# A change to a kernel

A Trainium2 kernel in raw Bass. Each change is traced through the code before it is run; then its result is given, and at the end why.

## The inputs

The reference program's inputs, by name, type and shape:

~~~text
x: float32 [50000, 256]
src: int32 [62500]
dst: int32 [62500]
L0_gnn_Wq: float32 [256, 256]
L0_gnn_bq: float32 [256]
L0_gnn_Wk: float32 [256, 256]
L0_gnn_bk: float32 [256]
L0_gnn_Wv: float32 [256, 256]
L0_gnn_bv: float32 [256]
L0_gnn_Wo: float32 [256, 256]
L0_gnn_bo: float32 [256]
L0_ffn_attention_mask: float32 [8, 1, 1, 64]
L0_ffn_wr: float32 [256, 1]
L0_ffn_br: float32 [1]
L0_ffn_w1: float32 [256, 1024]
L0_ffn_b1: float32 [1024]
L0_ffn_w2: float32 [1024, 256]
L0_ffn_b2: float32 [256]
~~~

## The kernel

This version passes the check below. Parts that the changes do not touch are left out, as marked.

~~~python
import concourse.bass as bass
from concourse import mybir
from concourse.alu_op_type import AluOpType as ALU
from contextlib import ExitStack
f32 = mybir.dt.float32
bf16 = mybir.dt.bfloat16
i32 = mybir.dt.int32
i16 = mybir.dt.int16
f16 = mybir.dt.float16
u16 = mybir.dt.uint16
ACT = mybir.ActivationFunctionType
AX = mybir.AxisListType.X
IDX = bass.IndirectOffsetOnAxis
ds = bass.ds
P = 128
D = 256
HEADS = 8
HD = D // HEADS
HID = 4 * D
EPS = 1e-5
BIG = 1e30
NONE = 65535
FAR = 70000.0
WS = 32.0
def gnn_ffn_kernel(nc, x, src, dst, Wq, bq, Wk, bk, Wv, bv, Wo, bo, wr, br, w1, b1, w2, b2, out):
    N = x.shape[0]
    E = src.shape[0]
    T = N // P
    REST = N - P * T
    G = 3
    NGRP = T // G
    assert T % (2 * G) == 0 and 0 < REST and REST % 16 == 0
    TC = T + G
    LO = 512
    HI = (N + LO - 1) // LO
    EP = 125
    EC = E // EP
    assert E == EP * EC and EC % 20 == 0
    JC = (-(-E // P) + 7) // 8 * 8
    JB = JC // 4
    assert JB <= P and JC <= 512
    LBASE = P
    LLEN = JC * P + 2 * P
    KK = max(1, N // 2) - 1
    FG = 4
    NFG = -(-KK // (FG * P))
    FC = NFG * FG
    KT = D // P
    HT = HID // P
    SCALE = HD ** -0.5
    qkv_t = nc.dram_tensor("qkv_t", [N, 3 * D], f32, kind="Internal").ap()
    attn_t = nc.dram_tensor("attn_t", [N, D], f32, kind="Internal").ap()
    cnt_t = nc.dram_tensor("cnt_t", [HI * LO, 1], f32, kind="Internal").ap()
    seen_t = nc.dram_tensor("seen_t", [HI * LO, 1], f32, kind="Internal").ap()
    lists = [nc.dram_tensor(f"list_{k}", [LLEN, 2], i32, kind="Internal").ap() for k in range(2)]
    reset_t = nc.dram_tensor("reset_t", [JC, P], f32, kind="Internal").ap()
    norm_t = nc.dram_tensor("norm_t", [N, 4], f32, kind="Internal").ap()
    def grouped(table, w):
        return table[0:P * T, :].rearrange("(p t) c -> p t c", t=T)
    with ExitStack() as ctx:
        def sb(name, shape, dt=f32):
            return ctx.enter_context(nc.sbuf_tensor(name, shape, dt))
        def sem(name):
            return ctx.enter_context(nc.semaphore(name))
        def pair(name):
            return [sem(f"{name}{u}") for u in range(2)]
# ... lines 67 to 77 left out
        iota = sb("iota", [P, LO], i16)
        digits = sb("digits", [P, 16])
# ... lines 80 to 82 left out
        zeros_b = sb("zeros_b", [P, LO], bf16)
        before = sb("before", [P, P])
# ... lines 85 to 89 left out
        SPACE = 18432
# ... lines 91 to 107 left out
        def early(*shape, dt=f32, each=1):
            return in_space("early", shape, dt, each)
        def late(*shape, dt=f32, each=1):
            return in_space("late", shape, dt, each)
        bank = [ctx.enter_context(nc.psum_tensor(f"qkv_ps{k}", [P, 1024], f32)) for k in range(2)]
        bank2 = [ctx.enter_context(nc.psum_tensor(f"ps{k}", [P, 512], f32)) for k in range(4)]
        qkv_ps = bank
        tp_ps = bank2[0:2]
        sort_ps = bank2[2:4]
# ... lines 117 to 124 left out
        lo_f = early(EP, EC)
        hi_f = early(EP, EC)
        oh_hi = early(EP, 4, P, dt=bf16, each=2)
        oh_lo = early(EP, 4, LO, dt=bf16, each=2)
        cnt_s = early(HI, LO)
        W = max(EC, JC)
# ... lines 131 to 137 left out
        base = sb("base", [P, 1])
# ... lines 139 to 244 left out
        spent = qkv[:, :, :, :].rearrange("p a b c -> p (a b c)")
        fz, fo = (spent[:, k * 2 * FG * D:(k + 1) * 2 * FG * D].rearrange("p (u c d) -> p u c d", u=2, c=FG)
                  for k in range(2))
        fzt = ends[:, :, :].rearrange("p a c -> p (a c)")[:, 0:2 * KT * FG * P].bitcast(f16)\
            .rearrange("p (u s k n) -> p u s k n", u=2, s=2, k=KT)
        up_ps = [*half[0:2], *[b[:, :] for b in sort_ps]]
        fy = late(P, 2, D)
        consts = sem("consts")
        aside = sem("aside")
        iota_ready = sem("iota_ready")
        edges_in = sem("edges_in")
        wqkv_in = sem("wqkv_in")
        wqkv_hi = sem("wqkv_hi")
        wqkv_lo = sem("wqkv_lo")
        late_in = sem("late_in")
        prefilled = sem("prefilled")
        hist_oh = sem("hist_oh")
        hist_free = sem("hist_free")
        hist_done = sem("hist_done")
        cnt_ready = sem("cnt_ready")
        cnt_stored = sem("cnt_stored")
        sort_oh = sem("sort_oh")
# ... lines 267 to 279 left out
        a_sd = sem("a_sd")
        a_h = sem("a_h")
        a_tp = sem("a_tp")
        a_hi = sem("a_hi")
# ... lines 284 to 323 left out
        ch_oh = sem("ch_oh")
        ch_free = sem("ch_free")
        ch_done = sem("ch_done")
        ch_ready = sem("ch_ready")
# ... lines 328 to 333 left out
        f_zh = sem("f_zh")
        f_zt = sem("f_zt")
        f_m1 = sem("f_m1")
        f_g = sem("f_g")
        f_h = sem("f_h")
        f_m2 = sem("f_m2")
        f_y = sem("f_y")
        f_o = sem("f_o")
        f_sc = pair("f_sc")
        cuts = [0, NGRP // 2 * 34 // 65, NGRP // 2 * 43 // 65, NGRP // 2 * 52 // 65]
        block = ctx.enter_context(nc.Block())
        @block.sync
        def _(sp):
            for k, s in enumerate((*a_stored, *b_stored)):
                sp.dma_start(opened[:, k, :], x[0:16, 0:16]).then_inc(s, 16)
            for k, e in enumerate((src, dst)):
                sp.dma_start(edge[:, k, :], e.rearrange("(p c) -> p c", c=EC)).then_inc(edges_in, 16)
            for k, w in enumerate((Wq, Wk, Wv)):
                sp.dma_start(wqkv_f[:, :, k * D:(k + 1) * D],
                             w.rearrange("(k p) n -> p k n", p=P)).then_inc(wqkv_in, 16)
            for k, b in enumerate((bq, bk, bv)):
                sp.dma_start(bqkv[:, k * D:(k + 1) * D],
                             b.rearrange("(a n) -> a n", a=1).partition_broadcast(P)).then_inc(wqkv_in, 16)
            sp.wait_ge(consts, 1)
            for l in lists:
                sp.dma_start(l.rearrange("(p c) k -> p (c k)", p=P), none[:, :]).then_inc(prefilled, 16)
            sp.dma_start(seen_t.rearrange("(p c) k -> p (c k)", p=HI), zeros[0:HI, :]).then_inc(prefilled, 16)
            def load_x(g, i, u, tail=False):
                if tail:
                    sp.dma_start(xg[0:REST, u, 0, :], x[P * T:N, :]).then_inc(ax_in[u], 16)
                else:
                    sp.dma_start(xg[:, u, :, :],
                                 grouped(x, D)[:, ds(g * G, G), :]).then_inc(ax_in[u], 16)
            def store_qkv(g, u, tail=False):
                if tail:
                    sp.dma_start(qkv_t[P * T:N, :], qkv[0:REST, u, 0, :]).then_inc(a_stored[u], 16)
                    sp.dma_start(attn_t[P * T:N, :], qkv[0:REST, u, 0, 2 * D:]).then_inc(a_stored[u], 16)
                else:
                    sp.dma_start(grouped(qkv_t, 3 * D)[:, ds(g * G, G), :], qkv[:, u, :, :])\
                      .then_inc(a_stored[u], 16)
                    sp.dma_start(grouped(attn_t, D)[:, ds(g * G, G), :], qkv[:, u, :, 2 * D:])\
                      .then_inc(a_stored[u], 16)
            def a_group(i, u, tail_next=False, load=True):
                g = 2 * i + u
                if load:
                    sp.wait_ge(a_h, g + 1)
                    load_x(g + 2, i, u, tail_next)
                sp.wait_ge(a_ev, 3 * g + 5)
                store_qkv(g, u)
            def a_loop(lo, hi):
                with sp.Fori(lo, hi) as i:
                    for u in range(2):
                        a_group(i, u)
            def load_list(k, p):
                sp.wait_ge(scattered, p)
                sp.dma_start(lst[:, :, :],
                             lists[k][LBASE:LBASE + JC * P, :].rearrange("(b j e) k -> j b (e k)", b=4, e=P))\
                  .then_inc(list_in, 16)
            load_x(0, 0, 0)
            load_x(1, 0, 1)
            sp.wait_ge(cnt_ready, 1)
            sp.dma_start(cnt_t.rearrange("(p c) k -> p (c k)", p=HI), cnt_s[:, :]).then_inc(cnt_stored, 16)
            a_loop(cuts[0], cuts[1])
            load_list(0, 1)
            a_loop(cuts[1], cuts[2])
            load_list(1, 2)
            a_loop(cuts[2], cuts[3])
            load_list(0, 3)
            a_loop(cuts[3], NGRP // 2 - 1)
            a_group(NGRP // 2 - 1, 0, tail_next=True)
            a_group(NGRP // 2 - 1, 1, load=False)
            sp.wait_ge(a_ev, 3 * NGRP + 3)
            store_qkv(NGRP, 0, tail=True)
            load_list(1, 4)
            for k, o in enumerate((-1, 1)):
                sp.dma_start(near[:, k, :, :],
                             lists[1][LBASE + o:LBASE + o + JC * P, :]
                             .rearrange("(b j e) k -> j b (e k)", b=4, e=P)).then_inc(list_in, 16)
            sp.wait_ge(reset_ready, 1)
            sp.dma_start(reset_t.rearrange("(b j) e -> j b e", b=4), reset_s[:, :, :])\
# ... lines 414 to 416 left out
            rows_of = lists[1].rearrange("(j e) k -> j (e k)", e=P)
            with sp.Fori(0, groups * 4) as i:
                for u in range(2):
                    sp.wait_ge(e_out[u], i + 1)
                    sp.dma_start(row_bc[:, u, :, :].rearrange("p e k -> p (e k)"),
                                 rows_of[ds(i * 2 + (u + 1), 1), :].partition_broadcast(P))\
                      .then_inc(e_row_in[u], 16)
                    sp.dma_start(reset_bc[:, u, :],
                                 reset_t[ds(i * 2 + u, 1), :].partition_broadcast(HEADS))\
                      .then_inc(e_row_in[u], 16)
            sp.wait_ge(e_end, 1)
            for k, (t, s) in enumerate(((cnt_t, cnt_n), (seen_t, seen_n))):
                sp.dma_start(s[:, 0:T], t[0:P * T, :].rearrange("(p t) c -> p (t c)", t=T))\
                  .then_inc(has_in, 16)
                sp.dma_start(s[0:REST, T:T + 1], t[P * T:N, :]).then_inc(has_in, 16)
            def load_b(g, u, tail=False, first=False):
                if not first:
                    sp.wait_ge(b_tp, 3 * g - 3)
                if tail:
                    sp.dma_start(ag[0:REST, u, 0, :], attn_t[P * T:N, :]).then_inc(b_in[u], 16)
                else:
                    sp.dma_start(ag[:, u, :, :], grouped(attn_t, D)[:, ds(g * G, G), :]).then_inc(b_in[u], 16)
                if not first:
                    sp.wait_ge(b_xb, g - 1)
                if tail:
                    sp.dma_start(xg[0:REST, u, 0, :], x[P * T:N, :]).then_inc(b_xin[u], 16)
                else:
                    sp.dma_start(xg[:, u, :, :], grouped(x, D)[:, ds(g * G, G), :]).then_inc(b_xin[u], 16)
            for u in range(2):
                load_b(u, u, first=True)
            with sp.Fori(0, NGRP // 2 - 1) as i:
                for u in range(2):
                    load_b(i * 2 + (u + 2), u)
            load_b(NGRP, 0, tail=True)
            sp.wait_ge(norm_ready, 1)
            sp.dma_start(grouped(norm_t, 4), norm_s[:, 0:T, :]).then_inc(norm_stored, 16)
            sp.dma_start(norm_t[P * T:N, :], norm_s[0:REST, T, :]).then_inc(norm_stored, 16)
        @block.gpsimd
        def _(pool):
            for k, s in enumerate((*sum(scat, []), *e_sc, *f_sc)):
                pool.dma_start(opened[:, 4 + k, :], x[0:16, 0:16]).then_inc(s, 16)
            table_end = pool.to_reg(N - 1)
            list_end = pool.to_reg(LLEN - 1)
            def alone():
                pool.sem_inc(aside, 1)
            pool.iota(iota[:, :], [[1, LO]], base=0, channel_multiplier=0).then_inc(iota_ready, 1)
            pool.memset(ones_b[:, :], 1.0)
            pool.memset(zeros_b[:, :], 0.0)
            pool.memset(zeros[:, :], 0.0)
            pool.memset(ones[:, :], 1.0)
            pool.memset(eps[:, :], EPS)
            pool.memset(none[:, :], NONE)
            pool.memset(ident[:, :], 0.0)
            pool.memset(from_here[:, :], -1.0)
            pool.memset(before[:, :], 1.0)
            pool.iota(digits[:, :], [[1, 16]], base=0, channel_multiplier=0,
                      allow_small_or_imprecise_dtypes=True)
            for k in range(16):
                pool.memset(bits[:, k:k + 1], float(1 << (15 - k)))
            pool.iota(node[:, 0:T], [[1, T]], base=0, channel_multiplier=T)
            pool.iota(node[:, T:TC], [[0, G]], base=P * T, channel_multiplier=1)
            pool.drain()
            pool.affine_select(out=ident[:, :], in_=ident[:, :], compare_op=ALU.not_equal, fill=1.0,
                               base=0, pattern=[[-1, P]], channel_multiplier=1)
            pool.affine_select(out=from_here[:, :], in_=from_here[:, :], compare_op=ALU.is_ge, fill=0.0,
                               base=0, pattern=[[-1, P]], channel_multiplier=1)
            pool.affine_select(out=before[:, :], in_=before[:, :], compare_op=ALU.is_gt, fill=0.0,
                               base=0, pattern=[[1, P]], channel_multiplier=-1)
            for t in (ends, rows_in, cntg, fn, cnt_n, seen_n):
                pool.memset(t[:], 0.0)
            pool.iota(pcol[:, :], [[0, 1]], base=0, channel_multiplier=1,
                      allow_small_or_imprecise_dtypes=True)
            pool.affine_select(out=live[:, :], in_=ones[:, 0:1], compare_op=ALU.is_gt, fill=0.0,
                               base=REST, pattern=[[0, 1]], channel_multiplier=-1)
            pool.drain().then_inc(consts, 1)
            pool.wait_ge(prefilled, 48)
            pool.wait_ge(pos_ready, 1)
            def scatter_block(k, u, start, width, n, count, target):
                pool.wait_ge(scat[k][u], count + 16)
                pool.tensor_copy(idx_blk[0:n, u, 0:width], pos_i[0:n, ds(start, width)])
                pool.tensor_copy(pay_blk[0:n, u, 0:width, :], pay[0:n, ds(start, width), :])
                pool.drain()
                for c in range(width):
                    pool.indirect_dma_start(target, IDX(ap=idx_blk[0:n, u, c:c + 1], axis=0),
                                            pay_blk[0:n, u, c, :], None,
                                            bounds_check=list_end, oob_is_err=False)\
                        .then_inc(scat[k][u], 16)
# ... lines 504 to 506 left out
            for u in range(2):
                pool.wait_ge(scat[0][u], EC // 20 * 160 + 16)
            pool.sem_inc(scattered, 1)
            pool.wait_ge(groups_ready, 1)
# ... lines 511 to 519 left out
            def gather(j, u):
                pool.tensor_copy(gidx[:, u, :], idx_all[:, ds(j, 1), :].rearrange("p a k -> p (a k)"))
                pool.drain()
                for t, k, dest in ((qkv_t, 0, rowg[:, u, :]), (qkv_t, 1, colg[:, u, :]),
                                   (cnt_t, 0, cntg[:, u, :])):
                    pool.indirect_dma_start(dest, None, t, IDX(ap=gidx[:, u, k:k + 1], axis=0),
                                            bounds_check=table_end, oob_is_err=False)\
                        .then_inc(e_in[u], 16)
# ... lines 528 to 549 left out
            def b_group(i, u):
                g = 2 * i + u
                pool.wait_ge(b_xin[u], 16 * i + 16)
                pool.wait_ge(b_x1, g + 1)
                pool.tensor_tensor(xb[:, u, :, :], xg[:, u, :, :],
                                   bos[:, :].unsqueeze(1).to_broadcast([P, G, D]), ALU.add)\
                    .then_inc(b_xb, 1)
# ... lines 557 to 561 left out
            def f_gather(g, i, u):
                pool.wait_ge(f_sc[u], i * (FG * 16) + 16)
                alone()
                pool.tensor_copy(fidx[:, u, :], chosen[:, ds(g * FG, FG)])
                pool.drain()
                for c in range(FG):
                    for t, dest in ((out, fu[:, u, c, :]), (norm_t, fn[:, u, c, :])):
                        pool.indirect_dma_start(dest, None, t, IDX(ap=fidx[:, u, c:c + 1], axis=0),
                                                bounds_check=table_end, oob_is_err=False)\
                            .then_inc(f_in[u], 16)
            def f_scatter(g, u):
                pool.wait_ge(f_o, g + 1)
                alone()
                for c in range(FG):
                    pool.indirect_dma_start(out, IDX(ap=fidx[:, u, c:c + 1], axis=0),
                                            fo[:, u, c, :], None,
                                            bounds_check=table_end, oob_is_err=False)\
                        .then_inc(f_sc[u], 16)
# ... lines 580 to 598 left out
        def _(act):
            act.dma_start(wo[:, :, :], Wo.rearrange("(k p) n -> p k n", p=P)).then_inc(late_in, 16)
            act.dma_start(b1s[:, :], b1.rearrange("(k p) -> p k", p=P),
                          allow_slow_non_contiguous=True).then_inc(late_in, 16)
            act.dma_start(brs[:, :], br.rearrange("(a n) -> a n", a=1).partition_broadcast(P))\
                .then_inc(late_in, 16)
# ... lines 605 to 610 left out
            act.sem_inc(b_at, 3)
            act.wait_ge(consts, 1)
            act.wait_ge(wqkv_in, 96)
            act.activation(wqkv[:, 0, :, :], wqkv_f[:, :, :], ACT.Copy, scale=WS).then_inc(wqkv_hi, 1)
            def a_high(g, u, k):
                act.wait_ge(a_tp, 3 * g + k + 1)
                act.activation(ht2[:, u, 0, k, :], tp_ps[(u * G + k) % 2][:, 0:D], ACT.Copy)\
                    .then_inc(a_hi, 1)
            def a_dev(g, u):
                act.wait_ge(a_var, g + 1)
                act.activation(sd[:, u, :], mv[:, u, :, 1], ACT.Sqrt, bias=eps[:, 0:1]).then_inc(a_sd, 1)
            def a_group(g, u, ahead=True):
                a_high(g + 1, 1 - u, 0)
                if ahead:
                    a_dev(g + 2, u)
                a_high(g + 1, 1 - u, 1)
                a_high(g + 1, 1 - u, 2)
# ... lines 628 to 654 left out
            def b_dev(g, u):
                act.wait_ge(b_var, g + 1)
                act.activation(sd[:, u, :], mv[:, u, :, 1], ACT.Sqrt, bias=eps[:, 0:1]).then_inc(b_sd, 1)
            def b_ht(g, u):
                for k in range(G):
                    act.wait_ge(b_tp, 3 * g + k + 1)
                    act.activation(ht[:, u, k, :], b_tp_ps[k][:, 0:D], ACT.Copy).then_inc(b_at, 1)
            def b_sum(g, i, u, tail=False):
                act.wait_ge(b_gain, g + 1)
                act.wait_ge(b_stored[u], 16 * i + 16)
# ... lines 665 to 690 left out
            def f_trans(g, u):
                for c in range(FG):
                    act.wait_ge(f_tp, FG * g + c + 1)
                    act.activation(fzt[:, u, 0, :, c * P:(c + 1) * P],
                                   tp_ps[c % 2][:, 0:D].rearrange("p (k n) -> p k n", k=KT), ACT.Copy)\
                        .then_inc(f_zh, 1)
            def f_gelu(g, u):
                for k in range(HT):
                    act.wait_ge(f_m1, HT * g + k + 1)
                    for dest in (fh[:, u, 0, k, :], up_ps[k % 4]):
                        last = act.activation(dest, up_ps[k % 4], ACT.Gelu_apprx_tanh,
                                              bias=b1s[:, k:k + 1], scale=1 / WS)
                    last.then_inc(f_g, 1)
            f_trans(0, 0)
            r = (NFG - 1) // 2
            with act.Fori(0, r) as i:
                for u in range(2):
                    f_gelu(i * 2 + u, u)
                    f_trans(i * 2 + (u + 1), 1 - u)
            f_gelu(2 * r, 0)
            if NFG % 2 == 0:
                f_trans(NFG - 1, 1)
                f_gelu(NFG - 1, 1)
        @block.tensor
        def _(pe):
            pe.wait_ge(consts, 1)
            hist = sort_ps[0][:, 0:LO]
            pe.sem_inc(hist_free, 4)
            pe.sem_inc(ch_free, 4)
            pe.matmul(hist, zeros_b[0:EP, 0:P], zeros_b[0:EP, :], start=True, stop=False)
            with pe.Fori(0, EC // 4) as i:
                for k in range(4):
                    pe.wait_ge(hist_oh, i * 4 + k + 1)
                    pe.matmul(hist, oh_hi[:, k, :], oh_lo[:, k, :], start=False, stop=False)\
                        .then_inc(hist_free, 1)
            pe.matmul(hist, zeros_b[0:EP, 0:P], zeros_b[0:EP, :], start=False, stop=True)\
                .then_inc(hist_done, 1)
            def rank_pass(k, n, w):
                with pe.Fori(0, 16) as d:
                    pe.wait_ge(sort_oh, d + (16 * k + 1))
                    pe.matmul(sort_ps[0][0:n, 0:w], from_here[0:n, 0:n], onehot[0:n, 0:w],
                              start=True, stop=True)
                    pe.matmul(sort_ps[1][0:n, 0:w], ones_b[0:n, 0:n], onehot[0:n, 0:w],
                              start=True, stop=True).then_inc(sort_mm, 1)
            def turn_list(k, parts):
                pe.wait_ge(list_f, k)
                for s, dest in parts:
                    for b in range(4):
                        last = pe.transpose(dest[:, b * JB:(b + 1) * JB], s[:, b, :], ident[0:JB, 0:JB])
                last.then_inc(list_t, 1)
            def split_product(ps, terms):
                steps = [(a, b, k) for k in terms for a, b in ((0, 0), (0, 1), (1, 0))]
                for n, (a, b, (lhs, rhs)) in enumerate(steps):
                    last = pe.matmul(ps, lhs(a), rhs(b), start=(n == 0), stop=(n == len(steps) - 1))
                return last
            def a_trans(g, u, k):
                n = u * G + k
                if k == 0:
                    pe.wait_ge(a_h, g + 1)
                pe.wait_ge(a_ht, 3 * g + k + 1)
                for c in range(KT):
                    last = pe.transpose(tp_ps[n % 2][:, c * P:(c + 1) * P],
                                        h[:, u, k, c * P:(c + 1) * P], ident[:, :])
                last.then_inc(a_tp, 1)
            def a_proj(g, u, k):
                pe.wait_ge(a_ht, 3 * g + k + 3)
                pe.wait_ge(a_ev, 3 * g + k + 1)
                ps = qkv_ps[(u * G + k) % 2]
                for a, b in ((0, 2 * D), (2 * D, 3 * D)):
                    last = split_product(ps[:, a:b],
                                         [(lambda s, c=c: ht2[:, u, s, k, c * P:(c + 1) * P],
                                           lambda s, c=c: wqkv[:, s, c, a:b]) for c in range(KT)])
                last.then_inc(a_mm, 1)
            def a_group(i, u):
                g = 2 * i + u
                for k in range(G):
                    a_proj(g, u, k)
                    a_trans(g + 1, 1 - u, k)
            def a_loop(lo, hi):
                with pe.Fori(lo, hi) as i:
                    for u in range(2):
                        a_group(i, u)
            rank_pass(0, EP, EC)
            for k in range(G):
                a_trans(0, 0, k)
            pe.wait_ge(wqkv_lo, 1)
            a_loop(cuts[0], cuts[1])
            for p, (lo, hi) in enumerate(((cuts[1], cuts[2]), (cuts[2], cuts[3]), (cuts[3], NGRP // 2))):
                turn_list(p + 1, ((lst_f[:, 0], sort_ps[0]), (lst_f[:, 1], sort_ps[1])))
                rank_pass(p + 1, P, JC)
                a_loop(lo, hi)
            for k in range(G):
                a_proj(NGRP, 0, k)
            turn_list(4, ((lst_f[:, 0], sort_ps[0]), (lst_f[:, 1], sort_ps[1]),
                          (near_f[:, 0], tp_ps[0]), (near_f[:, 1], tp_ps[1])))
            pe.wait_ge(groups_ready, 1)
            groups = pe.value_load(groups_i[0:1, 0:1], min_val=1, max_val=JC // 8)
            pe.wait_ge(cols_ready, 1)
            with pe.Fori(0, groups * 4) as i:
                for u in range(2):
                    c = i * 2 + u
# ... lines 792 to 794 left out
                    pe.matmul(half[3][:, 0:2 * HEADS + D], carrym[:, :], state[:, 1 - u, :],
                              start=True, stop=True)
                    pe.wait_ge(e_run, c + 1)
                    pe.sem_inc(aside, 1)
                    pe.transpose(half[1][:, 0:HEADS], run[:, u, :], ident[0:HEADS, 0:HEADS])\
                        .then_inc(e_rt, 1)
                    pe.wait_ge(e_runt, c + 1)
                    pe.matmul(half[2][:, 0:HEADS], lastm[:, :], runt[:, :], start=True, stop=True)\
                        .then_inc(e_max, 1)
                    pe.wait_ge(e_pv, c + 1)
                    pe.matmul(tp_ps[0][:, 0:D + HEADS], same[:, :], pv[:, :], start=True, stop=True)\
                        .then_inc(e_sum, 1)
            def b_trans(g, i, u, k):
                if k == 0:
                    pe.wait_ge(b_in[u], 16 * i + 16)
                pe.wait_ge(b_at, 3 * g + k + 1)
                for c in range(KT):
                    last = pe.transpose(b_tp_ps[k][:, c * P:(c + 1) * P],
                                        ag[:, u, k, c * P:(c + 1) * P], ident[:, :])
                last.then_inc(b_tp, 1)
            def b_proj(g, u, k):
                pe.wait_ge(b_at, 3 * g + k + 4)
                pe.wait_ge(b_x1t, 3 * g + k + 1)
                for c in range(KT):
                    last = pe.matmul(half[k][:, 0:D], ht[:, u, k, c * P:(c + 1) * P], wo[:, c, :],
                                     start=(c == 0), stop=(c == KT - 1))
                last.then_inc(b_mm, 1)
# ... lines 822 to 845 left out
            def list_column(k, wait, **flags):
                pe.wait_ge(ch_oh, wait)
                for s in range(2):
                    last = pe.matmul(sort_ps[s][:, 0:FC], oh_slot[:, k, s, :], oh_col[:, k, :], **flags)
                last.then_inc(ch_free, 1)
            for s in range(2):
                pe.matmul(sort_ps[s][:, 0:FC], zeros_b[:, 0:P], zeros_b[:, 0:FC], start=True, stop=False)
# ... lines 853 to 859 left out
            def f_trans(g, u):
                pe.wait_ge(f_z, g + 1)
                for c in range(FG):
                    pe.wait_ge(f_zt, FG * g + c + 1)
                    for k in range(KT):
                        last = pe.transpose(tp_ps[c % 2][:, k * P:(k + 1) * P],
                                            fz[:, u, c, k * P:(k + 1) * P], ident[:, :])
                    last.then_inc(f_tp, 1)
            def f_up(g, u):
                pe.wait_ge(f_zt, FG * g + FG + 2)
                for k in range(HT):
                    pe.wait_ge(f_h, HT * g + k + 1)
                    split_product(up_ps[k % 4],
                                  [(lambda s, c=c: w1s[:, s, c, k * P:(k + 1) * P],
                                    lambda s, c=c: fzt[:, u, s, c, :]) for c in range(KT)])\
                        .then_inc(f_m1, 1)
            def f_down(g, u, c):
                pe.wait_ge(f_y, FG * g + c + 1)
                split_product(half[2 + c % 2][:, 0:D],
                              [(lambda s, k=k: fh[:, u, s, k, c * P:(c + 1) * P],
                                lambda s, k=k: w2s[:, s, k, :]) for k in range(HT)]).then_inc(f_m2, 1)
            def f_group(g, u, ahead=True):
                f_up(g, u)
                pe.wait_ge(f_h, HT * g + HT + 4)
                f_down(g, u, 0)
                f_down(g, u, 1)
                if ahead:
                    f_trans(g + 1, 1 - u)
                f_down(g, u, 2)
                f_down(g, u, 3)
# ... lines 890 to 899 left out
        def _(dve):
            for s in (a_ht, a_ev, b_x1, f_y, f_zt):
                dve.sem_inc(s, 2)
            dve.sem_inc(b_x1t, 3)
            dve.sem_inc(f_h, 4)
            for s in e_out:
                dve.sem_inc(s, 1)
            dve.memset(state[:], 0.0)
            dve.memset(run[:], -BIG)
# ... lines 909 to 912 left out
            dve.tensor_copy(edge_f[:, :, :], edge[:, :, :])
            dve.tensor_scalar(lo_i[:, :], edge[:, 0, :], LO - 1, None, ALU.bitwise_and)
            dve.tensor_scalar(hi_i[:, :], edge[:, 0, :], LO.bit_length() - 1, None, ALU.logical_shift_right)
            for k in range(2):
                dve.tensor_copy(pay[0:EP, 0:EC, k], edge[:, k, :])
            dve.drain()
            dve.tensor_tensor(is_self[:, :], edge_f[:, 0, :], edge_f[:, 1, :], ALU.is_equal)
            dve.tensor_copy(lo_f[:, :], lo_i[:, :])
            dve.tensor_copy(hi_f[:, :], hi_i[:, :])
            dve.drain()
            dve.scalar_tensor_tensor(lo_f[:, :], lo_f[:, :], 1.0, is_self[:, :], ALU.add, ALU.mult)
            dve.drain()
            dve.tensor_scalar(lo_f[:, :], lo_f[:, :], -1.0, None, ALU.add)
            dve.drain()
            dve.wait_ge(iota_ready, 1)
            with dve.Fori(0, EC // 4) as i:
                for k in range(4):
                    dve.wait_ge(hist_free, i * 4 + k + 1)
                    dve.tensor_scalar(oh_hi[:, k, :], iota[0:EP, 0:P], hi_f[:, ds(i * 4 + k, 1)], None,
                                      ALU.is_equal)
                    dve.tensor_scalar(oh_lo[:, k, :], iota[0:EP, :], lo_f[:, ds(i * 4 + k, 1)], None,
                                      ALU.is_equal).then_inc(hist_oh, 1)
            dve.wait_ge(hist_done, 1)
            dve.tensor_copy(cnt_s[:, :], sort_ps[0][0:HI, 0:LO]).then_inc(cnt_ready, 1)
            def rank_pass(k, n, w):
                dve.memset(base[:, :], float(LBASE))
                dve.memset(pos[0:n, 0:w], FAR)
                dve.drain()
                with dve.Fori(0, 16) as d:
                    dve.tensor_scalar(onehot[0:n, 0:w], digit[0:n, 0:w], digits[0:n, ds(d, 1)], None,
                                      ALU.is_equal).then_inc(sort_oh, 1)
                    dve.wait_ge(sort_mm, d + (16 * k + 1))
                    dve.tensor_tensor_scan(upto[0:n, 0:w], sort_ps[1][0:n, 0:w], zeros[0:n, 0:w],
                                           base[0:n, 0:1], ALU.add, ALU.add)
                    dve.drain()
                    dve.tensor_tensor(place[0:n, 0:w], upto[0:n, 0:w], sort_ps[0][0:n, 0:w], ALU.add)
                    dve.tensor_copy(base[0:n, :], upto[0:n, w - 1:w])
                    dve.drain()
                    dve.copy_predicated(pos[0:n, 0:w], onehot[0:n, 0:w].bitcast(u16), place[0:n, 0:w])
                    dve.drain()
                dve.tensor_copy(pos_i[0:n, 0:w], pos[0:n, 0:w]).then_inc(pos_ready, 1)
            def list_floats(k):
                dve.wait_ge(list_in, 16 * k + (32 if k == 4 else 0))
                for s in range(2):
                    dve.tensor_copy(lst_f[:, s, :, :],
                                    lst[:, :, :].rearrange("j b (e k) -> j b e k", k=2)[:, :, :, s])
                    if k == 4:
                        dve.tensor_copy(near_f[:, s, :, :],
                                        near[:, s, :, :].rearrange("j b (e k) -> j b e k", k=2)[:, :, :, 0])
                dve.drain().then_inc(list_f, 1)
                dve.wait_ge(list_t, k)
            def list_pass(k):
                list_floats(k)
                dve.tensor_copy(row_i[:, :], sort_ps[0][:, 0:JC])
                dve.tensor_copy(pay[:, 0:JC, 0], sort_ps[0][:, 0:JC])
                dve.tensor_copy(pay[:, 0:JC, 1], sort_ps[1][:, 0:JC])
                dve.drain()
                dve.tensor_scalar(digit_i[:, 0:JC], row_i[:, :], 4 * k, 15, ALU.logical_shift_right,
                                  ALU.bitwise_and)
                dve.drain()
                dve.tensor_copy(digit[:, 0:JC], digit_i[:, 0:JC])
                dve.drain()
                rank_pass(k, P, JC)
            dve.tensor_scalar(digit_i[0:EP, 0:EC], edge[:, 0, :], 15, None, ALU.bitwise_and)
            dve.drain()
            dve.scalar_tensor_tensor(digit[0:EP, 0:EC], is_self[:, :], 16.0, digit_i[0:EP, 0:EC],
                                     ALU.mult, ALU.add)
            dve.drain()
            rank_pass(0, EP, EC)
            dve.tensor_scalar(groups_f[0:1, :], base[0:1, :], -float(LBASE), 1.0, ALU.add, ALU.max)
            dve.drain()
            dve.tensor_scalar(groups_i[0:1, :], groups_f[0:1, :], 8.0 * P - 1, None, ALU.add)
            dve.drain()
            dve.tensor_scalar(groups_i[0:1, :], groups_i[0:1, :], (8 * P).bit_length() - 1, None,
                              ALU.logical_shift_right).then_inc(groups_ready, 1)
            def a_stats(g, i, u):
                dve.wait_ge(ax_in[u], 16 * i + 16)
                for k in range(G):
                    dve.bn_stats(stats[:, u, k, :], xg[:, u, k, :])
                dve.drain()
                for k in range(G):
                    last = dve.bn_aggr(mv[:, u, k, :], stats[:, u, k, :])
                last.then_inc(a_var, 1)
            def a_norm(g, u):
                dve.wait_ge(a_sd, g + 1)
                dve.reciprocal(rs[:, u, :], sd[:, u, :])
                dve.drain()
                for k in range(G):
                    last = dve.tensor_scalar(h[:, u, k, :], xg[:, u, k, :], mv[:, u, k, 0:1],
                                             rs[:, u, k:k + 1], ALU.subtract, ALU.mult)
                last.then_inc(a_h, 1)
            def a_low(g, u, k):
                dve.wait_ge(a_hi, 3 * g + k + 1)
                dve.tensor_tensor(ht2[:, u, 1, k, :], tp_ps[(u * G + k) % 2][:, 0:D], ht2[:, u, 0, k, :],
                                  ALU.subtract).then_inc(a_ht, 1)
            def a_evac(g, u, k):
                dve.wait_ge(a_mm, 3 * g + k + 1)
                dve.scalar_tensor_tensor(qkv[:, u, k, :], qkv_ps[(u * G + k) % 2][:, 0:3 * D], 1 / WS,
                                         bqkv[:, :], ALU.mult, ALU.add).then_inc(a_ev, 1)
            def a_group(i, u, ahead=True):
                g = 2 * i + u
                dve.wait_ge(a_stored[u], 32 * i + 16)
                a_evac(g, u, 0)
                if ahead:
                    a_stats(g + 2, i + 1, u)
                a_low(g + 1, 1 - u, 0)
                a_evac(g, u, 1)
                a_low(g + 1, 1 - u, 1)
                if ahead:
                    a_norm(g + 2, u)
                a_evac(g, u, 2)
                a_low(g + 1, 1 - u, 2)
            def a_loop(lo, hi):
                with dve.Fori(lo, hi) as i:
                    for u in range(2):
                        a_group(i, u)
            dve.wait_ge(wqkv_hi, 1)
            dve.scalar_tensor_tensor(wqkv[:, 1, :, :], wqkv_f[:, :, :], WS, wqkv[:, 0, :, :],
                                     ALU.mult, ALU.subtract).then_inc(wqkv_lo, 1)
            dve.wait_ge(consts, 1)
            for u in range(2):
                a_stats(u, 0, u)
                a_norm(u, u)
            for k in range(G):
                a_low(0, 0, k)
            a_loop(cuts[0], cuts[1])
            list_pass(1)
            a_loop(cuts[1], cuts[2])
            list_pass(2)
            a_loop(cuts[2], cuts[3])
            list_pass(3)
            a_loop(cuts[3], NGRP // 2 - 1)
            a_group(NGRP // 2 - 1, 0)
            a_group(NGRP // 2 - 1, 1, ahead=False)
            dve.wait_ge(a_stored[0], 32 * (NGRP // 2) + 16)
            for k in range(G):
                a_evac(NGRP, 0, k)
            list_floats(4)
            row_ps, col_ps, prev_ps, next_ps = [b[:, 0:JC] for b in (*sort_ps, *tp_ps)]
            dve.tensor_copy(col_row[:, 0:JC], row_ps)
            dve.tensor_copy(col_next[:, 0:JC], next_ps)
# ... lines 1054 to 1058 left out
            dve.tensor_tensor(col_last[:, 0:JC], col_row[:, 0:JC], col_next[:, 0:JC], ALU.not_equal)
            dve.tensor_tensor(col_next[:, 0:JC], col_row[:, 0:JC], col_next[:, 0:JC], ALU.is_equal)
            dve.drain()
            dve.scalar_tensor_tensor(col_next[:, 0:JC], col_next[:, 0:JC], FAR, col_row[:, 0:JC],
# ... lines 1063 to 1071 left out
            def heads(t):
                return t.rearrange("p (h d) -> p h d", h=HEADS)
            def over_heads(t):
                return t.unsqueeze(2).to_broadcast([P, HEADS, HD])
# ... lines 1076 to 1141 left out
            def b_x(g, u):
                dve.wait_ge(b_xb, g + 1)
                dve.wait_ge(b_u, g + 1)
                for k in range(G):
                    dve.wait_ge(b_mm, 3 * g + k + 1)
                    last = dve.scalar_tensor_tensor(x1[:, u, k, :], half[k][:, 0:D],
                                                    has[:, ds(g * G + k, 1)], xb[:, u, k, :],
                                                    ALU.mult, ALU.add)
                    last.then_inc(b_x1t, 1)
            def b_stats(u):
                for k in range(G):
                    dve.bn_stats(stats[:, u, k, :], x1[:, u, k, :])
            def b_aggr(u):
                for k in range(G):
                    last = dve.bn_aggr(mv[:, u, k, :], stats[:, u, k, :])
                last.then_inc(b_var, 1)
            def b_step(g, u, ahead=True):
                if ahead:
                    b_x(g + 1, 1 - u)
# ... lines 1161 to 1248 left out
            def summed(n, column):
                dve.tensor_copy(cntc[:, :], column)
                dve.drain().then_inc(t_cnt, 1)
                dve.wait_ge(t_sum, n + 1)
                return half[1][:, 0:1]
# ... lines 1254 to 1291 left out
            def list_column(k, t, free):
                dve.wait_ge(ch_free, free)
                for s in range(2):
                    dve.tensor_scalar(oh_slot[:, k, s, :], iota[:, 0:P], slot_f[:, 0, t], node_f[:, s, t],
                                      ALU.is_equal, ALU.mult)
                dve.tensor_scalar(oh_col[:, k, :], iota[:, 0:FC], slot_f[:, 1, t], None, ALU.is_equal)\
                    .then_inc(ch_oh, 1)
# ... lines 1299 to 1312 left out
            def f_norm(g, i, u):
                dve.wait_ge(f_in[u], 2 * FG * 16 * (i + 1))
                for c in range(FG):
                    last = dve.tensor_scalar(fz[:, u, c, :], fu[:, u, c, :], fn[:, u, c, 0:1],
                                             fn[:, u, c, 1:2], ALU.mult, ALU.add)
                last.then_inc(f_z, 1)
            def f_zlow(g, u):
                for c in range(FG):
                    dve.wait_ge(f_zh, FG * g + c + 1)
                    dve.tensor_tensor(fzt[:, u, 1, :, c * P:(c + 1) * P],
                                      tp_ps[c % 2][:, 0:D].rearrange("p (k n) -> p k n", k=KT),
                                      fzt[:, u, 0, :, c * P:(c + 1) * P], ALU.subtract).then_inc(f_zt, 1)
            def f_hlow(g, u):
                for k in range(HT):
                    dve.wait_ge(f_g, HT * g + k + 1)
                    dve.tensor_tensor(fh[:, u, 1, k, :], up_ps[k % 4], fh[:, u, 0, k, :], ALU.subtract)\
                        .then_inc(f_h, 1)
            def f_out(g, i, u, c):
                if c == 0:
                    dve.wait_ge(f_sc[u], FG * 16 * i + 16)
                dve.wait_ge(f_m2, FG * g + c + 1)
                dve.scalar_tensor_tensor(fy[:, c % 2, :], half[2 + c % 2][:, 0:D], 1 / WS, b2s[:, :],
                                         ALU.mult, ALU.add).then_inc(f_y, 1)
                dve.drain()
                last = dve.scalar_tensor_tensor(fo[:, u, c, :], fy[:, c % 2, :], fn[:, u, c, 2:3],
                                                fu[:, u, c, :], ALU.mult, ALU.add)
                if c == FG - 1:
                    last.then_inc(f_o, 1)
            def f_group(g, i, u, ahead=True):
                f_hlow(g, u)
                if ahead:
                    f_norm(g + 1, i + u, 1 - u)
                f_out(g, i, u, 0)
                f_out(g, i, u, 1)
                if ahead:
                    f_zlow(g + 1, 1 - u)
                f_out(g, i, u, 2)
                f_out(g, i, u, 3)
# ... lines 1351 to 1359 left out
_INS = ["x", "src", "dst", "L0_gnn_Wq", "L0_gnn_bq", "L0_gnn_Wk", "L0_gnn_bk", "L0_gnn_Wv", "L0_gnn_bv",
        "L0_gnn_Wo", "L0_gnn_bo", "L0_ffn_wr", "L0_ffn_br", "L0_ffn_w1", "L0_ffn_b1", "L0_ffn_w2",
        "L0_ffn_b2"]
def kernel(**inputs):
# ... lines 1364 to 1368 left out
    for name in _INS:
        a = np.ascontiguousarray(inputs[name])
        arrays[f"in_{name}"] = a
        args.append(nc.dram_tensor(f"in_{name}", a.shape, mybir.dt.from_np(a.dtype),
                                   kind="ExternalInput").ap())
    shape = arrays["in_x"].shape
    out = nc.dram_tensor("out", shape, f32, kind="ExternalOutput").ap()
# ... lines 1376 to 1379 left out
~~~

## The check

Each version is built for the chip and then run in the instruction-level simulator with its race detector on. The run must end, and the outputs must be finite and agree with the reference within bounds. A version can fail by a data race, a semaphore race, a deadlock, NaN or inf, wrong values, a read of memory that it has not written, or a refusal by the build. The simulator fills memory that was never written with NaN and refuses most reads of bytes that still belong to an earlier tile.

## Change 1, to the kernel above

~~~diff
--- before.py
+++ after.py
@@ -251,7 +251,6 @@
         fy = late(P, 2, D)
         consts = sem("consts")
         aside = sem("aside")
-        iota_ready = sem("iota_ready")
         edges_in = sem("edges_in")
         wqkv_in = sem("wqkv_in")
         wqkv_hi = sem("wqkv_hi")
@@ -340,7 +339,7 @@
         f_y = sem("f_y")
         f_o = sem("f_o")
         f_sc = pair("f_sc")
-        cuts = [0, NGRP // 2 * 34 // 65, NGRP // 2 * 43 // 65, NGRP // 2 * 52 // 65]
+        cuts = [0, NGRP // 2 * 27 // 65, NGRP // 2 * 39 // 65, NGRP // 2 * 51 // 65]
         block = ctx.enter_context(nc.Block())
         @block.sync
         def _(sp):
@@ -358,7 +357,7 @@
             for l in lists:
                 sp.dma_start(l.rearrange("(p c) k -> p (c k)", p=P), none[:, :]).then_inc(prefilled, 16)
             sp.dma_start(seen_t.rearrange("(p c) k -> p (c k)", p=HI), zeros[0:HI, :]).then_inc(prefilled, 16)
-            def load_x(g, i, u, tail=False):
+            def load_x(g, u, tail=False):
                 if tail:
                     sp.dma_start(xg[0:REST, u, 0, :], x[P * T:N, :]).then_inc(ax_in[u], 16)
                 else:
@@ -376,8 +375,8 @@
             def a_group(i, u, tail_next=False, load=True):
                 g = 2 * i + u
                 if load:
-                    sp.wait_ge(a_h, g + 1)
-                    load_x(g + 2, i, u, tail_next)
+                    sp.wait_ge(a_h, g + 2)
+                    load_x(g + 3, 1 - u, tail_next)
                 sp.wait_ge(a_ev, 3 * g + 5)
                 store_qkv(g, u)
             def a_loop(lo, hi):
@@ -389,19 +388,23 @@
                 sp.dma_start(lst[:, :, :],
                              lists[k][LBASE:LBASE + JC * P, :].rearrange("(b j e) k -> j b (e k)", b=4, e=P))\
                   .then_inc(list_in, 16)
-            load_x(0, 0, 0)
-            load_x(1, 0, 1)
+            load_x(0, 0)
+            load_x(1, 1)
+            sp.wait_ge(a_h, 1)
+            load_x(2, 0)
+            a_loop(cuts[0], cuts[1])
             sp.wait_ge(cnt_ready, 1)
             sp.dma_start(cnt_t.rearrange("(p c) k -> p (c k)", p=HI), cnt_s[:, :]).then_inc(cnt_stored, 16)
-            a_loop(cuts[0], cuts[1])
             load_list(0, 1)
             a_loop(cuts[1], cuts[2])
             load_list(1, 2)
             a_loop(cuts[2], cuts[3])
             load_list(0, 3)
-            a_loop(cuts[3], NGRP // 2 - 1)
-            a_group(NGRP // 2 - 1, 0, tail_next=True)
-            a_group(NGRP // 2 - 1, 1, load=False)
+            a_loop(cuts[3], NGRP // 2 - 2)
+            a_group(NGRP // 2 - 2, 0)
+            a_group(NGRP // 2 - 2, 1, tail_next=True)
+            for u in range(2):
+                a_group(NGRP // 2 - 1, u, load=False)
             sp.wait_ge(a_ev, 3 * NGRP + 3)
             store_qkv(NGRP, 0, tail=True)
             load_list(1, 4)
@@ -459,7 +462,7 @@
             list_end = pool.to_reg(LLEN - 1)
             def alone():
                 pool.sem_inc(aside, 1)
-            pool.iota(iota[:, :], [[1, LO]], base=0, channel_multiplier=0).then_inc(iota_ready, 1)
+            pool.iota(iota[:, :], [[1, LO]], base=0, channel_multiplier=0)
             pool.memset(ones_b[:, :], 1.0)
             pool.memset(zeros_b[:, :], 0.0)
             pool.memset(zeros[:, :], 0.0)
@@ -714,17 +717,8 @@
         @block.tensor
         def _(pe):
             pe.wait_ge(consts, 1)
-            hist = sort_ps[0][:, 0:LO]
-            pe.sem_inc(hist_free, 4)
-            pe.sem_inc(ch_free, 4)
-            pe.matmul(hist, zeros_b[0:EP, 0:P], zeros_b[0:EP, :], start=True, stop=False)
-            with pe.Fori(0, EC // 4) as i:
-                for k in range(4):
-                    pe.wait_ge(hist_oh, i * 4 + k + 1)
-                    pe.matmul(hist, oh_hi[:, k, :], oh_lo[:, k, :], start=False, stop=False)\
-                        .then_inc(hist_free, 1)
-            pe.matmul(hist, zeros_b[0:EP, 0:P], zeros_b[0:EP, :], start=False, stop=True)\
-                .then_inc(hist_done, 1)
+            for s in (hist_free, ch_free):
+                pe.sem_inc(s, 4)
             def rank_pass(k, n, w):
                 with pe.Fori(0, 16) as d:
                     pe.wait_ge(sort_oh, d + (16 * k + 1))
@@ -775,6 +769,15 @@
                 a_trans(0, 0, k)
             pe.wait_ge(wqkv_lo, 1)
             a_loop(cuts[0], cuts[1])
+            hist = sort_ps[0][:, 0:LO]
+            pe.matmul(hist, zeros_b[0:EP, 0:P], zeros_b[0:EP, :], start=True, stop=False)
+            with pe.Fori(0, EC // 4) as i:
+                for k in range(4):
+                    pe.wait_ge(hist_oh, i * 4 + k + 1)
+                    pe.matmul(hist, oh_hi[:, k, :], oh_lo[:, k, :], start=False, stop=False)\
+                        .then_inc(hist_free, 1)
+            pe.matmul(hist, zeros_b[0:EP, 0:P], zeros_b[0:EP, :], start=False, stop=True)\
+                .then_inc(hist_done, 1)
             for p, (lo, hi) in enumerate(((cuts[1], cuts[2]), (cuts[2], cuts[3]), (cuts[3], NGRP // 2))):
                 turn_list(p + 1, ((lst_f[:, 0], sort_ps[0]), (lst_f[:, 1], sort_ps[1])))
                 rank_pass(p + 1, P, JC)
@@ -924,16 +927,6 @@
             dve.drain()
             dve.tensor_scalar(lo_f[:, :], lo_f[:, :], -1.0, None, ALU.add)
             dve.drain()
-            dve.wait_ge(iota_ready, 1)
-            with dve.Fori(0, EC // 4) as i:
-                for k in range(4):
-                    dve.wait_ge(hist_free, i * 4 + k + 1)
-                    dve.tensor_scalar(oh_hi[:, k, :], iota[0:EP, 0:P], hi_f[:, ds(i * 4 + k, 1)], None,
-                                      ALU.is_equal)
-                    dve.tensor_scalar(oh_lo[:, k, :], iota[0:EP, :], lo_f[:, ds(i * 4 + k, 1)], None,
-                                      ALU.is_equal).then_inc(hist_oh, 1)
-            dve.wait_ge(hist_done, 1)
-            dve.tensor_copy(cnt_s[:, :], sort_ps[0][0:HI, 0:LO]).then_inc(cnt_ready, 1)
             def rank_pass(k, n, w):
                 dve.memset(base[:, :], float(LBASE))
                 dve.memset(pos[0:n, 0:w], FAR)
@@ -975,6 +968,7 @@
                 rank_pass(k, P, JC)
             dve.tensor_scalar(digit_i[0:EP, 0:EC], edge[:, 0, :], 15, None, ALU.bitwise_and)
             dve.drain()
+            dve.wait_ge(consts, 1)
             dve.scalar_tensor_tensor(digit[0:EP, 0:EC], is_self[:, :], 16.0, digit_i[0:EP, 0:EC],
                                      ALU.mult, ALU.add)
             dve.drain()
@@ -1036,6 +1030,15 @@
             for k in range(G):
                 a_low(0, 0, k)
             a_loop(cuts[0], cuts[1])
+            with dve.Fori(0, EC // 4) as i:
+                for k in range(4):
+                    dve.wait_ge(hist_free, i * 4 + k + 1)
+                    dve.tensor_scalar(oh_hi[:, k, :], iota[0:EP, 0:P], hi_f[:, ds(i * 4 + k, 1)], None,
+                                      ALU.is_equal)
+                    dve.tensor_scalar(oh_lo[:, k, :], iota[0:EP, :], lo_f[:, ds(i * 4 + k, 1)], None,
+                                      ALU.is_equal).then_inc(hist_oh, 1)
+            dve.wait_ge(hist_done, 1)
+            dve.tensor_copy(cnt_s[:, :], sort_ps[0][0:HI, 0:LO]).then_inc(cnt_ready, 1)
             list_pass(1)
             a_loop(cuts[1], cuts[2])
             list_pass(2)
~~~

### Trace

1. The hunks in order.
- `iota_ready` is removed as a semaphore, and its increment leaves the pool `iota`.
- `cuts` move from 34/43/52 to 27/39/51 over 65.
- `load_x` loses `i`.
- SP `a_group` now waits `a_h >= g+2` and loads group g+3 into slot `1-u` of `xg`, signalling `ax_in[1-u]`.
- SP loads group 2 up front. The `cnt_t` store from `cnt_s` moves behind the first `a_loop`, and the last groups are peeled differently.
- PE moves the histogram (bank `sort_ps[0]`, semaphores `hist_oh`, `hist_free`, `hist_done`) from before rank pass 0 to after the first `a_loop`.
- DVE moves its histogram half (`oh_hi`, `oh_lo`, `cnt_s`) the same way and gains `wait_ge(consts, 1)` before the `digit` computation.

2. `xg` slots. Does a load overwrite a group still being read? Group g+3 takes slot (g+3)%2 = 1-u, which held g+1. Its last reader is `a_norm(g+1)`, whose final instruction makes `a_h` = g+2.
- Prologue: groups 0 and 1 go to slots 0 and 1. `wait_ge(a_h, 1)` follows `a_norm(0)`, and group 2 takes slot 0.
- g=0: wait 2, load 3 in slot 1.
- g=1: wait 3 (`a_norm(2)`, in DVE group 0), load 4 in slot 0.
- g=60: wait 62, load 63 in slot 1, which held 61.

The bytes are free each time.

3. `ax_in` counts. `a_stats(g, i, u)` waits `16*i+16`. Slot 0 receives 0, 2, 4 and so on in order, so group 4 brings 48 = 16*2+16. Can two loads on one semaphore be in flight? Load g+3 is issued after `a_norm(g+1)`, and DVE waited for load g+1 before it. One load per semaphore is open, so the full increment is unambiguous, as the Trainium skill's DMA page demands.

4. The end. Let H = `NGRP // 2`. `a_loop(cuts[3], H-2)` ends with i = H-3, u = 1, which loads 2H-5+3 = NGRP-2 into slot 0. `a_group(H-2, 0)` loads NGRP-1 into slot 1. `a_group(H-2, 1, tail_next=True)` has g = NGRP-3 and loads the tail, group NGRP, into slot 0. DVE reads it by `a_stats(g + 2, i + 1, u)` at i = H-1, u = 0: wait 16*H+16, and slot 0 has had H+1 loads, which matches. The two `load=False` groups still store. With H = 65 the cuts are 27, 39, 51, and the last loop is 51 to 63. Smaller graphs could make that range empty or negative; the cuts are written in units of 65, so H = 65 is taken.

5. Can SP and DVE wait on each other in the loop? SP at g needs `a_h` g+2, given in DVE group g-1, then `a_ev` 3g+5, which is 2 preset plus 3(g+1), given in DVE group g. DVE group g needs stores of g-2 (`a_stored[u] >= 32*i+16`) and load g+2, issued in SP group g-1 before the store of g-1. Every dependency points backwards. At the first trip, load 2 needs only `a_norm(0)`, which depends on loads 0 and 1, `consts`, ACT and rank pass 0. No cycle.

6. Phase boundary. DVE runs rank 0, groups up to 2*27-1 = 53, histogram, `list_pass(1)`. PE runs rank 0, three `a_trans`, the same groups, histogram, `turn_list(1)`. SP's group 53 waits `a_h` 55, and DVE group 53 raises it to 56. Its `a_ev` wait of 164 is met by 2+3*54. SP then waits `cnt_ready`, which needs PE, DVE and ACT but no later step of SP. `load_list(0, 1)` follows and DVE waits for it in `list_floats(1)`, after the histogram. PE's histogram needs nothing from SP. The pool's `cnt_stored` wait is in left-out lines; the chain to `cnt_stored` uses `consts` but no later pool step, so any place after `consts` can be served.

7. PSUM bank `sort_ps[0]`. The new opening matmul `start=True` on `hist` has no wait directly before it. Could DVE still be reading rank pass 0's result there? Its last read is `place`, followed by drains, with `a_norm(0)` later on DVE. PE has passed `pe.wait_ge(a_h, 1)` in `a_trans(0, 0, 0)`, so the read has finished. Do the pipeline's matmuls disturb the accumulation? None is issued on PE between the opening and closing histogram matmuls, and `qkv_ps` and `tp_ps` are other tensors. The opening zero matmul covers P = 128 output partitions and all 512 columns, so `first_mm` clears the bank and quadrants whole, as the Trainium skill's PSUM page describes.

8. Leaving the bank. DVE reads `sort_ps[0][0:HI, 0:LO]` after `hist_done`. PE next writes the bank in `turn_list(1)` after `list_f >= 1`, incremented by a DVE drain behind that copy. ACT's late `a_high` reads are on `tp_ps`. No collision.

9. Histogram handshake. `hist_free` starts at 4; trip 0 waits 1 to 4, and trip i waits 4i+k+1, meaning the matmul of trip i-1 on slot k finished. PE waits `hist_oh` 4i+k+1. Total waits reach EC, all provided. `oh_hi` and `oh_lo` are written before use.

10. Constants. `iota_ready` went. Who now orders `iota`, `digits` and `zeros` for DVE? Formerly rank pass 0 got `digits` and `zeros` through `hist_done`, which stood behind PE's `consts`. Now `dve.wait_ge(consts, 1)` stands before `digit` and rank pass 0. The pool drain that increments `consts` follows all those writes. The histogram's `iota` read comes later still. No printed wait on `iota_ready` remains; PE keeps its own `consts` wait.

11. Lifetimes. `lo_f` and `hi_f` must now survive rank pass 0 and 54 groups, with `pos`, `digit` and `base` written meanwhile. `lo_f`, `hi_f`, `oh_hi`, `oh_lo` and `cnt_s` are separate `early(...)` calls. `in_space` is left out, as are lines 131 to 137, so sharing inside the early space cannot be checked. Printed writers in between name other buffers. The last value writes to `lo_f` and `hi_f` are followed by drains, and no allocation changes size.

12. `cnt_s` and `cnt_t`. The store waits `cnt_ready`, attached to the copy itself. `cnt_s` is written once. Overwriting its bytes from the late space would need order after `cnt_stored`; the printed gather of `cnt_t` belongs to the edge phase, and the moved store still precedes SP's later list loads. The waiter itself is not printed.

13. Weighing. Slots, counts, bank handover and constants all close. The riskiest new access is the unguarded opening matmul on `sort_ps[0]` after the projection loop, closed by `pe.wait_ge(a_h, g + 1)` in `a_trans`. The residual risk is a hidden overlay on the histogram inputs or on `cnt_s`. The forecast is a pass.

Verdict before the run: it passes the check (chance of passing: 88 in 100).

### Result

The version passed the check.

## Why change 1 passed

A near version failed with a data race:

~~~text
RaceCondition: Single-core race (core 0)
READ(digits) without proper synchronization with prior op WRITE(digits) which is Pool instruction #28, but this READ is only synchronized with Pool instructions through #4.
Prior Instruction I-489 :  PL Iota out=[dt.float32@digits_set:[[16, 128], [1, 16]]] pattern=[[1, 16]] base=0 channel_multiplier=0 
[cut]
~~~

From that version to this one:

~~~diff
--- before.py
+++ after.py
@@ -252,5 +252,4 @@
         consts = sem("consts")
         aside = sem("aside")
-        iota_ready = sem("iota_ready")
         edges_in = sem("edges_in")
         wqkv_in = sem("wqkv_in")
@@ -464,5 +463,5 @@
             def alone():
                 pool.sem_inc(aside, 1)
-            pool.iota(iota[:, :], [[1, LO]], base=0, channel_multiplier=0).then_inc(iota_ready, 1)
+            pool.iota(iota[:, :], [[1, LO]], base=0, channel_multiplier=0)
             pool.memset(ones_b[:, :], 1.0)
             pool.memset(zeros_b[:, :], 0.0)
@@ -970,4 +969,5 @@
             dve.tensor_scalar(digit_i[0:EP, 0:EC], edge[:, 0, :], 15, None, ALU.bitwise_and)
             dve.drain()
+            dve.wait_ge(consts, 1)
             dve.scalar_tensor_tensor(digit[0:EP, 0:EC], is_self[:, :], 16.0, digit_i[0:EP, 0:EC],
                                      ALU.mult, ALU.add)
@@ -1031,5 +1031,4 @@
                 a_low(0, 0, k)
             a_loop(cuts[0], cuts[1])
-            dve.wait_ge(iota_ready, 1)
             with dve.Fori(0, EC // 4) as i:
                 for k in range(4):
~~~

The easiest place to break was the first DVE `rank_pass`. It reads `digits` and `zeros`, which Pool writes. In the old kernel DVE reached that pass after `dve.wait_ge(hist_done, 1)`, and PE had done `pe.wait_ge(consts, 1)` before its histogram, so `hist_done` carried the order with Pool. Moving the histogram behind the first `a_loop` takes that chain away from rank pass 0.

The new `dve.wait_ge(consts, 1)` before the `digit` computation replaces it. `consts` is incremented by a Pool `drain` that follows the `iota` of `digits` and the memset of `zeros`.

The near version lacks that line. Its DVE wait on `iota_ready` stands after `a_loop(cuts[0], cuts[1])`, and its other printed `consts` wait comes after `rank_pass(0, EP, EC)`. The message names exactly `READ(digits)` against the Pool Iota writing `digits`, Pool instruction #28, with the read synchronized only through #4. The rule, that a cross-engine read needs a wait ordered after the write, is in the message, and the Trainium skill's overview says that engines synchronize only through semaphores.

The early `consts` wait also covers the later read of `iota`, so `iota_ready` became unnecessary. The bank `sort_ps[0]` is safe at its new place because PE passed `pe.wait_ge(a_h, g + 1)` in `a_trans(0, 0, 0)`, after DVE finished rank pass 0.

On a chip. No chip run of this version is shown, and a pass in the simulator leaves that open.

The trace in hindsight. The forecast was right. Step 10 decided it: it named the lost chain through `hist_done` and the new `consts` wait that replaces it. Step 13 ranked the opening matmul on `sort_ps[0]` as riskiest, while the near run broke on `digits`.

Step 5 is false where it says `a_norm(0)` "depends on loads 0 and 1": DVE runs `a_stats(0, 0, 0)` and `a_norm(0, 0)` before `a_stats(1, 0, 1)`, so it needs load 0 alone. The absence of a cycle stands.

Step 4 guessed H = 65. Steps 6, 11 and 12 rested on left-out lines: the waiter on `cnt_stored`, and the overlays made by `in_space`. The pass settles these doubts for the checked shapes in the simulator only.

To carry over. When a block is moved later on several engines, list the waits inside it and check which reads that now come first relied on them, including order carried through another engine's semaphore, as `hist_done` carried `consts`.
